# First full kernel for the gated cross-attention and FFN block: a five-engine, hand-synchronised software pipeline with split-float32r scores

A Trainium2 kernel in raw Bass, reviewed for correctness before it was run.

## The reference

~~~python
import numpy as np
import jax
import jax.numpy as jnp
def _softmax(x, axis=-1):
    return jax.nn.softmax(x, axis=axis)
def _gelu(x):
    return jax.nn.gelu(x, approximate=True)
def _silu(x):
    return jax.nn.silu(x)
def _sigmoid(x):
    return jax.nn.sigmoid(x)
def _layernorm(x, axis=-1, eps=1e-05):
    m = jnp.mean(x, axis=axis, keepdims=True)
    v = jnp.var(x, axis=axis, keepdims=True)
    return (x - m) / jnp.sqrt(v + eps)
def _scatter_add(tgt, idx, src, axis=0):
    return tgt.at[idx].add(src)
def _segment_sum(src, seg, n):
    return jax.ops.segment_sum(src, seg, n)
kernel_name = 'mk_flamingo_gated_d1_seqx_r8_68d43a'
def setup_inputs(seed: int=0):
    np.random.seed(seed)
    _w = jnp.asarray
    def _rec_inputs():
        import jax
        import jax.numpy as jnp
        _rk = jax.random.key(seed)
        x = -0.0002928 + 1 * jax.random.normal(jax.random.fold_in(_rk, 1), (32, 128, 128), jnp.float32)
        _lenS = 128 - jax.random.randint(jax.random.fold_in(_rk, 7), (32,), 0, max(1, 128 // 4) + 1, jnp.int32)
        _lenS2 = 128 - jax.random.randint(jax.random.fold_in(_rk, 8), (32,), 0, max(1, 128 // 4) + 1, jnp.int32)
        _ctx_1024P = jax.random.normal(jax.random.fold_in(_rk, 11), (32, 16, 128), jnp.float32)
        _ctx_1024c = jax.random.dirichlet(jax.random.fold_in(_rk, 511), 0.3 * jnp.ones((16,), jnp.float32), (32, 128))
        _ctx_1024t = jnp.einsum('bsk,bkd->bsd', _ctx_1024c, _ctx_1024P)
        _ctx_1024t = _ctx_1024t * jax.lax.rsqrt(jnp.mean(jnp.square(_ctx_1024t)) + 1e-12) * 0.953939
        ctx_1024 = -1.39393e-06 + 0.999914 * (_ctx_1024t + 0.3 * jax.random.normal(jax.random.fold_in(_rk, 611), (32, 128, 128), jnp.float32))
        _g = jax.random.normal(jax.random.fold_in(_rk, 9001), (2, 1), jnp.float32)
        _g = jnp.sign(_g) * jnp.maximum(jnp.abs(_g), 1.0) + (_g == 0) * 1.0
        g_xattn = _g[0]
        g_ffn = _g[1]
        return (x, ctx_1024, g_xattn, g_ffn)
    x, ctx_1024, g_xattn, g_ffn = _rec_inputs()
    def _L0_xattn_setup():
        import jax, jax.numpy as jnp
        import numpy as np
        DIM = 128
        N_HEADS = 16
        HEAD_DIM = DIM // N_HEADS
        B, N, M = (2, 256, 256)
        key = jax.random.key(seed)
        ks = jax.random.split(key, 10)
        s = 1.0 / np.sqrt(DIM)
        return {'x1': jax.random.normal(ks[0], (B, N, DIM), dtype=jnp.float32), 'x2': jax.random.normal(ks[1], (B, M, DIM), dtype=jnp.float32), 'Wq': jax.random.normal(ks[2], (DIM, DIM), dtype=jnp.float32) * s, 'bq': jnp.zeros((DIM,), dtype=jnp.float32), 'Wk': jax.random.normal(ks[3], (DIM, DIM), dtype=jnp.float32) * s, 'bk': jnp.zeros((DIM,), dtype=jnp.float32), 'Wv': jax.random.normal(ks[4], (DIM, DIM), dtype=jnp.float32) * s, 'bv': jnp.zeros((DIM,), dtype=jnp.float32), 'Wo': jax.random.normal(ks[5], (DIM, DIM), dtype=jnp.float32) * s, 'bo': jnp.zeros((DIM,), dtype=jnp.float32)}
    _L0_xattn_all = _L0_xattn_setup()
    _L0_xattn_in = {k: v for k, v in _L0_xattn_all.items() if k in ('Wq', 'bq', 'Wk', 'bk', 'Wv', 'bv', 'Wo', 'bo')}
    del _L0_xattn_all
    def _L0_ffn_setup():
        import jax, jax.numpy as jnp
        import numpy as np
        DIM = 128
        HIDDEN = 384
        SCALE = 1.0 / 127.0
        def _dequant(w_int, dtype):
            return w_int.astype(dtype) * jnp.asarray(SCALE, dtype)
        key = jax.random.key(seed)
        k_x, k_g, k_u, k_d = jax.random.split(key, 4)
        x = jax.random.normal(k_x, (4, 256, DIM), dtype=jnp.float32)
        w_gate = jax.random.randint(k_g, (HIDDEN, DIM), -127, 128, dtype=jnp.int32)
        w_up = jax.random.randint(k_u, (HIDDEN, DIM), -127, 128, dtype=jnp.int32)
        w_down = jax.random.randint(k_d, (DIM, HIDDEN), -127, 128, dtype=jnp.int32)
        return {'x': x, 'w_gate': w_gate, 'w_up': w_up, 'w_down': w_down}
    _L0_ffn_all = _L0_ffn_setup()
    _L0_ffn_in = {k: v for k, v in _L0_ffn_all.items() if k in ('w_gate', 'w_up', 'w_down')}
    del _L0_ffn_all
    return {'x': x, 'ctx_1024': ctx_1024, 'g_xattn': g_xattn, 'g_ffn': g_ffn, 'L0_xattn_Wq': _L0_xattn_in['Wq'], 'L0_xattn_bq': _L0_xattn_in['bq'], 'L0_xattn_Wk': _L0_xattn_in['Wk'], 'L0_xattn_bk': _L0_xattn_in['bk'], 'L0_xattn_Wv': _L0_xattn_in['Wv'], 'L0_xattn_bv': _L0_xattn_in['bv'], 'L0_xattn_Wo': _L0_xattn_in['Wo'], 'L0_xattn_bo': _L0_xattn_in['bo'], 'L0_ffn_w_gate': _L0_ffn_in['w_gate'], 'L0_ffn_w_up': _L0_ffn_in['w_up'], 'L0_ffn_w_down': _L0_ffn_in['w_down']}
def reference(x, ctx_1024, g_xattn, g_ffn, L0_xattn_Wq, L0_xattn_bq, L0_xattn_Wk, L0_xattn_bk, L0_xattn_Wv, L0_xattn_bv, L0_xattn_Wo, L0_xattn_bo, L0_ffn_w_gate, L0_ffn_w_up, L0_ffn_w_down):
    import jax
    import jax.numpy as jnp
    def _L0_xattn_ref(x1, x2, Wq, bq, Wk, bk, Wv, bv, Wo, bo):
        import jax, jax.numpy as jnp
        import numpy as np
        DIM = 128
        N_HEADS = 16
        HEAD_DIM = DIM // N_HEADS
        B, N, M = (2, 256, 256)
        b, n, _ = x1.shape
        m = x2.shape[1]
        q = x1 @ Wq.T + bq
        k = x2 @ Wk.T + bk
        v = x2 @ Wv.T + bv
        q = q.reshape(b, n, N_HEADS, HEAD_DIM).transpose(0, 2, 1, 3)
        k = k.reshape(b, m, N_HEADS, HEAD_DIM).transpose(0, 2, 1, 3)
        v = v.reshape(b, m, N_HEADS, HEAD_DIM).transpose(0, 2, 1, 3)
        scale = 1.0 / jnp.sqrt(jnp.asarray(HEAD_DIM, dtype=q.dtype))
        scores = jnp.einsum('bhnd,bhmd->bhnm', q, k) * scale
        attn = jax.nn.softmax(scores, axis=-1)
        o = jnp.einsum('bhnm,bhmd->bhnd', attn, v)
        o = o.transpose(0, 2, 1, 3).reshape(b, n, DIM)
        return o @ Wo.T + bo
    def _L0_ffn_ref(x, w_gate, w_up, w_down):
        import jax, jax.numpy as jnp
        import numpy as np
        DIM = 128
        HIDDEN = 384
        SCALE = 1.0 / 127.0
        def _dequant(w_int, dtype):
            return w_int.astype(dtype) * jnp.asarray(SCALE, dtype)
        wg = _dequant(w_gate, x.dtype)
        wu = _dequant(w_up, x.dtype)
        wd = _dequant(w_down, x.dtype)
        gate = jnp.einsum('bsd,hd->bsh', x, wg)
        up = jnp.einsum('bsd,hd->bsh', x, wu)
        h = jax.nn.silu(gate) * up
        return jnp.einsum('bsh,dh->bsd', h, wd)
    x = x + jnp.tanh(g_xattn[0]) * _L0_xattn_ref(_layernorm(x, axis=-1), ctx_1024, L0_xattn_Wq, L0_xattn_bq, L0_xattn_Wk, L0_xattn_bk, L0_xattn_Wv, L0_xattn_bv, L0_xattn_Wo, L0_xattn_bo)
    x = x + jnp.tanh(g_ffn[0]) * _L0_ffn_ref(_layernorm(x, axis=-1), L0_ffn_w_gate, L0_ffn_w_up, L0_ffn_w_down)
    return x
_drawn_inputs = setup_inputs
def setup_inputs(seed=0):
    import zlib
    import numpy as np
    out = dict(_drawn_inputs(seed))
    spreads = {'L0_xattn_bq': (0.0, 0.31),
     'L0_xattn_bk': (0.0, 0.8),
     'L0_xattn_bv': (0.0, 0.1),
     'L0_xattn_bo': (0.0, 0.1)}
    factors = {}
    for name, (base, spread) in spreads.items():
        noise = np.random.default_rng([zlib.crc32(name.encode()), seed]).standard_normal(out[name].shape)
        drawn = base * np.exp(spread * noise) if base else spread * noise
        out[name] = jnp.asarray(drawn.astype(out[name].dtype))
    for name, factor in factors.items():
        out[name] = (out[name] * factor).astype(out[name].dtype)
    return out
~~~

## The kernel

A first version; none has passed the check yet.

The kernel runs layernorm, 16-head cross-attention, the tanh-gated residual and the gated FFN for 32 sequences, two per block, as one software pipeline over five instruction streams. Queries and keys are split into high and low float32r parts, stacked on 96 partitions and spread by DMA into block-diagonal "wide" operands, so that one matmul scores four heads. Scores are computed twice: once to find row maxima, and once transposed, with the negated maximum added by a bf16 selector matmul before Exp. A ones column in V yields the softmax denominators, and counting semaphores with closed-form targets let the middle steps run in a hardware loop.

~~~python
from contextlib import ExitStack
import concourse.bass as bass
from concourse import mybir
F32 = mybir.dt.float32
F32R = mybir.dt.float32r
BF16 = mybir.dt.bfloat16
I32 = mybir.dt.int32
ALU = mybir.AluOpType
ACT = mybir.ActivationFunctionType
AX = mybir.AxisListType.X
D = 128
S = 128
HD = 8
GRP = 4
HPG = 4
HEADS = GRP * HPG
ROWS = HPG * HD
NSLOT = 3
KROWS = NSLOT * ROWS
SEQ = 2
T = SEQ * S
HID_T = 3
PAIRS = HEADS // 2
VW = HD + 1
EPS = 1e-5
W_SCALE = 1.0 / 127.0
SCORE_SCALE = float(HD) ** -0.5
DMA = 16
Q_SLOTS = ("hi", "hi", "lo")
K_SLOTS = ("hi", "lo", "hi")
class Step:
    def __init__(self, i, p, blocks):
        self.i, self.p, self.blocks = i, p, blocks
        self.n = 2 * i + p
    def block(self, k):
        return 2 * self.i + (self.p + k)
    def par(self, k):
        return (self.p + k) % 2
    def half(self, k):
        return self.i + (self.p + k) // 2
    def has(self, k):
        return not isinstance(self.n, int) or 0 <= self.n + k < self.blocks
def build(nc, x, ctx_in, g_xattn, g_ffn, Wq, bq, Wk, bk, Wv, bv, Wo, bo, w_gate, w_up, w_down, out):
    NB = x.shape[0] // SEQ
    x_v = x.rearrange("(n b) t c -> n t b c", b=SEQ)
    c_v = ctx_in.rearrange("(n b) t c -> n t b c", b=SEQ)
    out_v = out.rearrange("(n b) t c -> n t b c", b=SEQ)
    with ExitStack() as stack:
        def sb(name, shape, dt=F32):
            return stack.enter_context(nc.sbuf_tensor(name, shape, dt))
        totals = {}
        def sem(name, total):
            s = stack.enter_context(nc.semaphore(name))
            totals[s] = total
            return s
        def wait(eng, s, count):
            if isinstance(count, int):
                count = min(count, totals[s])
                if count <= 0:
                    return
            eng.wait_ge(s, count)
        w_nat = sb("w_nat", [D, 4, D])
        gu_int = sb("gu_int", [D, 2, HID_T, D], I32)
        dn_int = sb("dn_int", [D, HID_T, D], I32)
        gu_nat = sb("gu_nat", [D, 2, HID_T, D])
        dn_nat = sb("dn_nat", [D, HID_T, D])
        wqT, wkT, wvT, woT = (sb(n, [D, D]) for n in ("wqT", "wkT", "wvT", "woT"))
        guT = sb("guT", [D, 2, HID_T, D])
        dnT = sb("dnT", [D, HID_T, D])
        ident = sb("ident", [D, D])
        ident_bf = sb("ident_bf", [D, D], BF16)
        head_sel = sb("head_sel", [D, HEADS, D], BF16)
        b_row = sb("b_row", [1, 2, D])
        b_row_p = sb("b_row_p", [1, 2, D])
        b_col = sb("b_col", [D, 2])
        one = sb("one", [1, 1])
        bv_col = sb("bv_col", [D, 1])
        bv_wide = sb("bv_wide", [D, D])
        bo_all = sb("bo_all", [D, D])
        gates = sb("gates", [D, 2])
        tanh_x = sb("tanh_x", [D, 1])
        tanh_f = sb("tanh_f", [D, 1])
        out_bias = sb("out_bias", [D, D])
        neg_half = sb("neg_half", [D, SEQ])
        x_in = sb("x_in", [S, 2, SEQ, D])
        c_in = sb("c_in", [S, 2, SEQ, D])
        x_res = sb("x_res", [S, 2, SEQ, D])
        stats = sb("stats", [S, 2, SEQ, 6])
        mean_var = sb("mean_var", [S, 2, SEQ, 2])
        var_eps = sb("var_eps", [S, 2, SEQ])
        rstd = sb("rstd", [S, 2, SEQ])
        xn = sb("xn", [S, SEQ, D])
        xcT = sb("xcT", [D, 2, T])
        nat = {(w, part): sb(f"{w}_{part}", [D, T], F32R) for w in "qk" for part in ("hi", "lo")}
        plain = {w: sb(f"{w}_plain", [KROWS, 2, GRP, T], F32R) for w in "qk"}
        wide = {w: sb(f"{w}_wide", [KROWS, 2, GRP, HPG, T], F32R) for w in "qk"}
        v_ones = sb("v_ones", [S, 2, SEQ, HEADS, VW])
        neg_max = sb("neg_max", [S, 2, HEADS])
        neg_max_bf = sb("neg_max_bf", [S, 2, HEADS], BF16)
        neg_max_T = sb("neg_max_T", [D, SEQ, S], BF16)
        probs = sb("probs", [S, 2, HPG * S])
        o_raw = sb("o_raw", [D, 2, 2, S])
        o_inv = sb("o_inv", [S, 2, 2, GRP])
        o_tok = sb("o_tok", [S, D])
        oT = sb("oT", [D, S])
        x1 = sb("x1", [S, 2, SEQ, D])
        xn2 = sb("xn2", [S, SEQ, D])
        xn2T = sb("xn2T", [D, T])
        th = sb("th", [D, T])
        gated = sb("gated", [D, T])
        hT = sb("hT", [D, HID_T, T])
        x2 = sb("x2", [S, 2, SEQ, D])
        def bank(name):
            return stack.enter_context(nc.psum_tensor(name, [128, 512], F32))
        ps_a = [bank("ps_a0"), bank("ps_a1")]
        ps_b = [bank("ps_b0"), bank("ps_b1")]
        ps_o = bank("ps_o")
        ps_t = bank("ps_t")
        ps_g = bank("ps_g")
        ps_m = bank("ps_m")
        ps_t_bf = ps_t[:, :].bitcast(BF16)
        BT = NB * SEQ
        w_attn_in = sem("w_attn_in", 4 * DMA)
        w_ffn_in = sem("w_ffn_in", 3 * DMA)
        small_in = sem("small_in", 6 * DMA)
        x_loaded = [sem(f"x_loaded{i}", NB // 2 * DMA) for i in range(2)]
        c_loaded = [sem(f"c_loaded{i}", NB // 2 * DMA) for i in range(2)]
        res_loaded = [sem(f"res_loaded{i}", NB // 2 * DMA) for i in range(2)]
        PL, WD = NSLOT * GRP * DMA, HPG * DMA
        plain_landed = {w: sem(f"{w}_plain_landed", NB * PL) for w in "qk"}
        wide_landed = {w: sem(f"{w}_wide_landed", NB * WD) for w in "qk"}
        stored = [sem(f"stored{i}", NB // 2 * DMA) for i in range(2)]
        ident_set = sem("ident_set", 3)
        cleared = {"k": sem("k_cleared", 2), "q": sem("q_cleared", 2)}
        rows_set = sem("rows_set", 3)
        consts_set = sem("consts_set", 6)
        ffn_w_f32 = sem("ffn_w_f32", 2)
        tanh_ready = sem("tanh_ready", 2)
        attn_w_turned = sem("attn_w_turned", 1)
        attn_w_ready = sem("attn_w_ready", 5)
        bias_summed = sem("bias_summed", 1)
        bias_ready = sem("bias_ready", 1)
        ffn_w_turned = sem("ffn_w_turned", 1)
        gu_w_ready = sem("gu_w_ready", 2)
        dn_w_ready = sem("dn_w_ready", 1)
        a_done = sem("a_done", BT * GRP)
        b_done = sem("b_done", BT * GRP)
        av_done = sem("av_done", BT * GRP)
        max_turned = sem("max_turned", BT)
        o_turned = sem("o_turned", BT)
        otok_turned = sem("otok_turned", BT)
        proj_done = sem("proj_done", BT)
        gu_done = sem("gu_done", NB * HID_T)
        down_done = sem("down_done", BT)
        v_done = sem("v_done", NB)
        xc_turned = sem("xc_turned", NB)
        qk_done = sem("qk_done", NB)
        xn2_turned = sem("xn2_turned", NB)
        max_T_ready = sem("max_T_ready", BT)
        exp_done = sem("exp_done", BT * GRP)
        o_raw_ready = sem("o_raw_ready", BT)
        oT_ready = sem("oT_ready", BT)
        v_ready = sem("v_ready", NB)
        xcT_ready = sem("xcT_ready", NB)
        hi_ready = {w: sem(f"{w}_hi_ready", NB) for w in "qk"}
        xn2T_ready = sem("xn2T_ready", NB)
        th_ready = sem("th_ready", NB * HID_T)
        max_done = sem("max_done", BT * GRP)
        max_hi = sem("max_hi", BT)
        max_split = sem("max_split", BT)
        lo_ready = {w: sem(f"{w}_lo_ready", NB) for w in "qk"}
        stats_done = [sem("stats1_done", BT), sem("stats2_done", BT)]
        mean_var_done = [sem("mean_var1_done", BT), sem("mean_var2_done", BT)]
        var_ready = [sem("var1_ready", NB), sem("var2_ready", NB)]
        gated_done = sem("gated_done", NB * HID_T)
        h_ready = sem("h_ready", NB * HID_T)
        o_inv_done = sem("o_inv_done", 2 * BT)
        o_tok_ready = sem("o_tok_ready", 2 * BT)
        x1_ready = sem("x1_ready", BT)
        x2_ready = sem("x2_ready", BT)
        rstd_done = [sem("rstd1_done", NB), sem("rstd2_done", NB)]
        centred = [sem("centred1", NB), sem("centred2", NB)]
        xn_ready = sem("xn_ready", NB)
        xn2_ready = sem("xn2_ready", NB)
        res_ready = sem("res_ready", NB)
        def run(eng, step, first, last, loop_first, loop_last):
            for n in range(first, loop_first):
                step(Step(n // 2, n % 2, NB))
            with eng.Fori(loop_first // 2, (loop_last + 1) // 2) as i:
                for p in range(2):
                    step(Step(i, p, NB))
            for n in range(loop_last + 1, last + 1):
                step(Step(n // 2, n % 2, NB))
        FIRST, LAST = -2, NB + 1
        LOOP_FIRST, LOOP_LAST = 2, NB - 3
        block = stack.enter_context(nc.Block())
        @block.sync
        def _(sp):
            def load_inputs(st, k):
                n, p = st.block(k), st.par(k)
                wait(sp, xn_ready, n - 1)
                sp.dma_start(x_in[:, p], x_v[n]).then_inc(x_loaded[p], DMA)
                wait(sp, xc_turned, n - 1)
                sp.dma_start(c_in[:, p], c_v[n]).then_inc(c_loaded[p], DMA)
            def step(st):
                n, p = st.n, st.p
                if st.has(0):
                    wait(sp, x1_ready, SEQ * (n - 1))
                    sp.dma_start(x_res[:, p], x_v[st.block(0)]).then_inc(res_loaded[p], DMA)
                if st.has(3):
                    load_inputs(st, 3)
                if st.has(-2):
                    wait(sp, x2_ready, SEQ * (n - 1))
                    sp.dma_start(out_v[st.block(-2)], x2[:, p]).then_inc(stored[p], DMA)
                if st.has(2):
                    for w, slots in (("k", K_SLOTS), ("q", Q_SLOTS)):
                        wait(sp, a_done, 8 * (n + 1))
                        wait(sp, b_done, 8 * (n + 1))
                        wait(sp, hi_ready[w], n + 3)
                        wait(sp, lo_ready[w], n + 3)
                        for slot, part in enumerate(slots):
                            for g in range(GRP):
                                sp.dma_start(plain[w][ROWS * slot:ROWS * (slot + 1), p, g, :].bitcast(F32),
                                             nat[w, part][ROWS * g:ROWS * (g + 1), :].bitcast(F32)
                                             ).then_inc(plain_landed[w], DMA)
                        if isinstance(n, int) and n < 0:
                            wait(sp, cleared[w], n + 3)
                        wait(sp, plain_landed[w], PL * (n + 3))
                        for j in range(HPG):
                            sp.dma_start(wide[w][j:KROWS:HPG, p, :, j, :].bitcast(F32),
                                         plain[w][j:KROWS:HPG, p, :, :].bitcast(F32)
                                         ).then_inc(wide_landed[w], DMA)
            load_inputs(Step(-1, 1, NB), 1)
            sp.dma_start(w_nat[:, 0, :], Wq).then_inc(w_attn_in, DMA)
            sp.dma_start(w_nat[:, 1, :], Wk).then_inc(w_attn_in, DMA)
            sp.dma_start(w_nat[:, 2, :], Wv).then_inc(w_attn_in, DMA)
            sp.dma_start(w_nat[:, 3, :], Wo).then_inc(w_attn_in, DMA)
            sp.dma_start(b_row[:, 0, :], bq.unsqueeze(0)).then_inc(small_in, DMA)
            sp.dma_start(b_row[:, 1, :], bk.unsqueeze(0)).then_inc(small_in, DMA)
            sp.dma_start(bv_col[:, :], bv.unsqueeze(1)).then_inc(small_in, DMA)
            sp.dma_start(bo_all[:, :], bo.partition_broadcast(D)).then_inc(small_in, DMA)
            sp.dma_start(gates[:, 0:1], g_xattn.partition_broadcast(D)).then_inc(small_in, DMA)
            sp.dma_start(gates[:, 1:2], g_ffn.partition_broadcast(D)).then_inc(small_in, DMA)
            sp.dma_start(gu_int[:, 0], w_gate.rearrange("(t p) d -> p t d", p=D)).then_inc(w_ffn_in, DMA)
            sp.dma_start(gu_int[:, 1], w_up.rearrange("(t p) d -> p t d", p=D)).then_inc(w_ffn_in, DMA)
            sp.dma_start(dn_int[:, :, :], w_down.rearrange("p (t d) -> p t d", t=HID_T)).then_inc(w_ffn_in, DMA)
            run(sp, step, FIRST, LAST, LOOP_FIRST, LOOP_LAST - 2)
            for p in range(2):
                sp.wait_ge(stored[p], NB // 2 * DMA)
        @block.gpsimd
        def _(pool):
            def normalise(which, src, dst, ready, n):
                wait(pool, var_ready[which], n + 1)
                pool.tensor_tensor(rstd[:, which, :], var_eps[:, which, :], neg_half[:, :],
                                   ALU.pow).then_inc(rstd_done[which], 1)
                wait(pool, rstd_done[which], n + 1)
                pool.tensor_tensor(dst[:, :, :], src,
                                   mean_var[:, which, :, 0].unsqueeze(2).to_broadcast([S, SEQ, D]),
                                   ALU.subtract).then_inc(centred[which], 1)
                wait(pool, centred[which], n + 1)
                pool.tensor_tensor(dst[:, :, :], dst[:, :, :],
                                   rstd[:, which, :].unsqueeze(2).to_broadcast([S, SEQ, D]),
                                   ALU.mult).then_inc(ready, 1)
            def step(st):
                n = st.n
                if st.has(0):
                    wait(pool, res_loaded[st.par(0)], DMA * (st.half(0) + 1))
                    pool.tensor_tensor(x_res[:, st.p], x_res[:, st.p],
                                       out_bias[:, :].unsqueeze(1).to_broadcast([S, SEQ, D]),
                                       ALU.add).then_inc(res_ready, 1)
                if st.has(2):
                    wait(pool, xc_turned, n + 2)
                    normalise(0, x_in[:, st.par(2)], xn, xn_ready, st.block(2))
                if st.has(-1):
                    wait(pool, xn2_turned, n - 1)
                    normalise(1, x1[:, st.par(-1)], xn2, xn2_ready, st.block(-1))
            pool.memset(ident[:, :], 0.0).then_inc(ident_set, 1)
            pool.wait_ge(ident_set, 1)
            pool.affine_select(out=ident[:, :], in_=ident[:, :], compare_op=ALU.not_equal, fill=1.0, base=0,
                               pattern=[[-1, D]], channel_multiplier=1).then_inc(ident_set, 1)
            pool.memset(neg_half[:, :], -0.5).then_inc(ident_set, 1)
            pool.wait_ge(ident_set, 3)
            pool.memset(wide["q"][:, 0].bitcast(F32), 0.0).then_inc(cleared["q"], 1)
            step(Step(-1, 0, NB))
            pool.memset(wide["q"][:, 1].bitcast(F32), 0.0).then_inc(cleared["q"], 1)
            step(Step(-1, 1, NB))
            pool.wait_ge(bias_ready, 1)
            run(pool, step, 0, LAST, LOOP_FIRST, LOOP_LAST)
        @block.vector
        def _(dve):
            def moments(which, src, m, used):
                wait(dve, used, m)
                for b in range(SEQ):
                    dve.bn_stats(stats[:, which, b, :], src[:, b, :]).then_inc(stats_done[which], 1)
                wait(dve, stats_done[which], SEQ * (m + 1))
                dve.wait_ge(consts_set, 6)
                for b in range(SEQ):
                    dve.bn_aggr(mean_var[:, which, b, :], stats[:, which, b, :]).then_inc(mean_var_done[which], 1)
                wait(dve, mean_var_done[which], SEQ * (m + 1))
                dve.tensor_scalar(var_eps[:, which, :], mean_var[:, which, :, 1], EPS, None,
                                  ALU.add).then_inc(var_ready[which], 1)
            def step(st):
                n, p = st.n, st.p
                for u in range(8):
                    b, g = u // GRP, u % GRP
                    if st.has((b + 1) // SEQ):
                        nxt = 2 * n + b + 1
                        a = GRP * nxt + g
                        wait(dve, a_done, a + 1)
                        if g == 0:
                            wait(dve, max_split, nxt - 1)
                        dve.tensor_reduce(neg_max[:, 1 - b, g * HPG:(g + 1) * HPG],
                                          ps_a[u % 2][:, :].rearrange("p (j k) -> p j k", j=HPG),
                                          AX, ALU.max, negate=True).then_inc(max_done, 1)
                        if g == GRP - 1:
                            wait(dve, max_done, a + 1)
                            wait(dve, max_turned, nxt)
                            dve.tensor_copy(neg_max_bf[:, 0, :], neg_max[:, 1 - b, :]).then_inc(max_hi, 1)
                            wait(dve, max_hi, nxt + 1)
                            dve.tensor_tensor(neg_max_bf[:, 1, :], neg_max[:, 1 - b, :], neg_max_bf[:, 0, :],
                                              ALU.subtract).then_inc(max_split, 1)
                    if u < HID_T and st.has(-2):
                        c = HID_T * (n - 2) + u
                        wait(dve, th_ready, c + 1)
                        wait(dve, h_ready, c)
                        dve.scalar_tensor_tensor(out=gated[:, :], in0=th[:, :], scalar=1.0, in1=ps_g[:, 0:T],
                                                 op0=ALU.add, op1=ALU.mult).then_inc(gated_done, 1)
                        wait(dve, gated_done, c + 1)
                        wait(dve, down_done, SEQ * (n - 2))
                        dve.tensor_tensor(hT[:, u, :], gated[:, :], ps_g[:, T:2 * T],
                                          ALU.mult).then_inc(h_ready, 1)
                    if u == 2 and st.has(2):
                        wait(dve, x_loaded[st.par(2)], DMA * (st.half(2) + 1))
                        moments(0, x_in[:, st.par(2)], n + 2, xn_ready)
                    if g == 1 and st.has(b - 1):
                        t = 2 * n + b - 1
                        wait(dve, o_turned, t + 1)
                        wait(dve, o_tok_ready, 2 * t)
                        o_v = ps_t[:, :].rearrange("p (r i c w) -> p r i c w", r=2, i=2, c=GRP)
                        tok_v = o_tok[:, :].rearrange("p (r c i d) -> p r c i d", r=2, c=GRP, i=2)
                        for i in range(2):
                            dve.reciprocal(o_inv[:, i], o_v[:, :, i, :, VW * i + HD]).then_inc(o_inv_done, 1)
                        wait(dve, o_inv_done, 2 * t + 2)
                        wait(dve, otok_turned, t)
                        for i in range(2):
                            dve.tensor_tensor(tok_v[:, :, :, i, :], o_v[:, :, i, :, VW * i:VW * i + HD],
                                              o_inv[:, i].unsqueeze(3).to_broadcast([S, 2, GRP, HD]),
                                              ALU.mult).then_inc(o_tok_ready, 1)
                    if u == 7 and st.has(2):
                        wait(dve, hi_ready["k"], n + 3)
                        wait(dve, hi_ready["q"], n + 3)
                        for w, c in (("k", 1), ("q", 0)):
                            wait(dve, plain_landed[w], PL * (n + 2))
                            dve.scalar_tensor_tensor(out=nat[w, "lo"][:, :], in0=ps_g[:, T * c:T * (c + 1)],
                                                     scalar=b_col[:, c:c + 1],
                                                     in1=nat[w, "hi"][:, :].bitcast(F32),
                                                     op0=ALU.add, op1=ALU.subtract).then_inc(lo_ready[w], 1)
                    if g == 3 and st.has(b - 1):
                        t = 2 * n + b - 1
                        pt, bt = st.par(b - 1), 1 - b
                        wait(dve, proj_done, t + 1)
                        wait(dve, res_ready, st.block(b - 1) + 1)
                        wait(dve, x2_ready, t - 3)
                        dve.tensor_tensor(x1[:, pt, bt, :], ps_m[:, 0:D], x_res[:, pt, bt, :],
                                          ALU.add).then_inc(x1_ready, 1)
                    if u == 4 and st.has(-1):
                        wait(dve, x1_ready, SEQ * n)
                        moments(1, x1[:, st.par(-1)], n - 1, xn2_ready)
                    if u in (4, 5) and st.has(-2):
                        s = u - 4
                        wait(dve, down_done, SEQ * (n - 2) + s + 1)
                        wait(dve, stored[p], DMA * st.half(-2))
                        dve.tensor_tensor(x2[:, p, s, :], ps_m[:, 0:D], x1[:, p, s, :],
                                          ALU.add).then_inc(x2_ready, 1)
            dve.memset(one[:, :], 1.0).then_inc(consts_set, 1)
            dve.memset(ps_o[:, :], 0.0).then_inc(consts_set, 1)
            dve.memset(v_ones[:, :, :, :, :], 1.0).then_inc(consts_set, 1)
            dve.memset(neg_max_T[:, :, :], 0.0).then_inc(consts_set, 1)
            dve.wait_ge(ident_set, 2)
            dve.tensor_copy(ident_bf[:, :], ident[:, :]).then_inc(consts_set, 1)
            dve.wait_ge(consts_set, 5)
            dve.tensor_tensor(head_sel[:, :, :], ident_bf[:, 0:HEADS].unsqueeze(2).to_broadcast([D, HEADS, D]),
                              ident_bf[:, HEADS:2 * HEADS].unsqueeze(2).to_broadcast([D, HEADS, D]),
                              ALU.add).then_inc(consts_set, 1)
            dve.wait_ge(small_in, 6 * DMA)
            for w in range(2):
                dve.tensor_copy(b_row_p[:, w, :].rearrange("p (g d j) -> p g j d", g=GRP, d=HD),
                                b_row[:, w, :].rearrange("p (g j d) -> p g j d", g=GRP, d=HD)
                                ).then_inc(rows_set, 1)
            dve.tensor_copy(bv_wide[:, :], bv_col[:, 0:1].to_broadcast([D, D])).then_inc(rows_set, 1)
            dve.memset(wide["k"][:, 0].bitcast(F32), 0.0).then_inc(cleared["k"], 1)
            dve.wait_ge(attn_w_turned, 1)
            dve.wait_ge(tanh_ready, 2)
            for w, wT in enumerate((wqT, wkT)):
                dve.tensor_copy(wT[:, :].rearrange("p (g d j) -> p g j d", g=GRP, d=HD),
                                ps_g[:, D * w:D * (w + 1)].rearrange("p (g j d) -> p g j d", g=GRP, d=HD)
                                ).then_inc(attn_w_ready, 1)
            dve.tensor_copy(wvT[:, :], ps_g[:, 2 * D:3 * D]).then_inc(attn_w_ready, 1)
            dve.tensor_scalar(woT[:, :], ps_g[:, 3 * D:4 * D], tanh_x[:, :], None, ALU.mult).then_inc(attn_w_ready, 1)
            dve.tensor_copy(b_col[:, :], ps_m[:, 0:2]).then_inc(attn_w_ready, 1)
            dve.wait_ge(bias_summed, 1)
            dve.scalar_tensor_tensor(out=out_bias[:, :], in0=bo_all[:, :], scalar=tanh_x[:, :], in1=ps_a[0][:, 0:D],
                                     op0=ALU.mult, op1=ALU.add).then_inc(bias_ready, 1)
            step(Step(-1, 0, NB))
            dve.wait_ge(ffn_w_turned, 1)
            dve.tensor_scalar(dnT[:, :, :], ps_t[:, 0:HID_T * D].rearrange("p (t d) -> p t d", t=HID_T),
                              tanh_f[:, :], 0.5, ALU.mult, ALU.mult).then_inc(dn_w_ready, 1)
            dve.memset(wide["k"][:, 1].bitcast(F32), 0.0).then_inc(cleared["k"], 1)
            run(dve, step, -1, LAST, LOOP_FIRST, LOOP_LAST)
        @block.scalar
        def _(act):
            def step(st):
                n, p = st.n, st.p
                for u in range(8):
                    b, g = u // GRP, u % GRP
                    seq = 2 * n + b
                    slot = GRP * seq + g
                    t = seq - 1
                    if g == 0 and st.has(0):
                        wait(act, max_turned, seq + 1)
                        wait(act, b_done, GRP * (seq - 1))
                        act.copy(neg_max_T[0:2 * HEADS, b, :], ps_t_bf[0:2 * HEADS, 0:S]).then_inc(max_T_ready, 1)
                    if g == 1 and st.has(b - 1):
                        wait(act, av_done, GRP * (t + 1))
                        wait(act, o_turned, t)
                        act.copy(o_raw[:, :, :, :], ps_o[:, :].rearrange("p (r i q) -> p r i q", r=2, i=2)
                                 ).then_inc(o_raw_ready, 1)
                    if u < HID_T and st.has(-2):
                        c = HID_T * (n - 2) + u
                        wait(act, gu_done, c + 1)
                        wait(act, gated_done, c)
                        act.activation(th[:, :], ps_g[:, 0:T], ACT.Tanh, scale=0.5).then_inc(th_ready, 1)
                    if g == 2 and st.has(b - 1):
                        wait(act, otok_turned, t + 1)
                        wait(act, proj_done, t)
                        act.copy(oT[:, :], ps_t[:, 0:S]).then_inc(oT_ready, 1)
                    if u == 3 and st.has(1):
                        wait(act, v_done, n + 2)
                        wait(act, av_done, 8 * n)
                        act.copy(v_ones[:, st.par(1), :, :, 0:HD],
                                 ps_g[:, 0:T].rearrange("p (b h d) -> p b h d", b=SEQ, h=HEADS)
                                 ).then_inc(v_ready, 1)
                    if u == 6 and st.has(2):
                        wait(act, xc_turned, n + 3)
                        wait(act, v_done, n + 2)
                        wait(act, qk_done, n + 2)
                        act.copy(xcT[:, :, :], ps_g[:, :].rearrange("p (w t) -> p w t", w=2)).then_inc(xcT_ready, 1)
                    if u == 7 and st.has(2):
                        wait(act, qk_done, n + 3)
                        for w, c in (("k", 1), ("q", 0)):
                            wait(act, plain_landed[w], PL * (n + 2))
                            act.activation(nat[w, "hi"][:, :], ps_g[:, T * c:T * (c + 1)], ACT.Identity,
                                           bias=b_col[:, c:c + 1]).then_inc(hi_ready[w], 1)
                    if u == 7 and st.has(-1):
                        wait(act, xn2_turned, n)
                        wait(act, gu_done, HID_T * (n - 1))
                        act.copy(xn2T[:, :], ps_t[:, 0:T]).then_inc(xn2T_ready, 1)
                    if st.has(0):
                        wait(act, b_done, slot + 1)
                        wait(act, av_done, slot - 1)
                        act.activation(probs[:, u % 2, :], ps_b[u % 2][:, :], ACT.Exp,
                                       scale=SCORE_SCALE).then_inc(exp_done, 1)
            act.wait_ge(small_in, 6 * DMA)
            act.activation(tanh_x[:, :], gates[:, 0:1], ACT.Tanh).then_inc(tanh_ready, 1)
            act.activation(tanh_f[:, :], gates[:, 1:2], ACT.Tanh).then_inc(tanh_ready, 1)
            act.wait_ge(w_ffn_in, 3 * DMA)
            act.activation(gu_nat[:, :, :, :], gu_int[:, :, :, :], ACT.Copy, scale=W_SCALE).then_inc(ffn_w_f32, 1)
            act.activation(dn_nat[:, :, :], dn_int[:, :, :], ACT.Copy, scale=W_SCALE).then_inc(ffn_w_f32, 1)
            act.wait_ge(consts_set, 6)
            act.wait_ge(attn_w_ready, 5)
            step(Step(-1, 0, NB))
            act.wait_ge(ffn_w_turned, 1)
            for w in range(2):
                act.copy(guT[:, w, :, :], ps_b[w][:, 0:HID_T * D].rearrange("p (t d) -> p t d", t=HID_T)
                         ).then_inc(gu_w_ready, 1)
            run(act, step, -1, LAST, LOOP_FIRST, LOOP_LAST)
        @block.tensor
        def _(pe):
            def values(n, b, g, par):
                seq = SEQ * n + b
                wait(pe, exp_done, GRP * seq + g + 1)
                if g == 0:
                    wait(pe, o_raw_ready, seq)
                    wait(pe, v_ready, n + 1)
                for jj in range(2):
                    pair = 2 * g + jj
                    r, c = pair // GRP, pair % GRP
                    mm = pe.matmul(ps_o[32 * c:32 * c + 2 * VW, r * 2 * S:(r + 1) * 2 * S],
                                   v_ones[:, par, b, 2 * pair:2 * pair + 2, :],
                                   probs[:, g % 2, jj * 2 * S:(jj + 1) * 2 * S], start=True, stop=True)
                mm.then_inc(av_done, 1)
            def step(st):
                n, p = st.n, st.p
                for u in range(8):
                    b, g = u // GRP, u % GRP
                    seq = 2 * n + b
                    slot = GRP * seq + g
                    t = seq - 1
                    kb = (b + 1) // SEQ
                    if st.has(kb):
                        a = slot + GRP
                        nb, pp = 1 - b, st.par(kb)
                        if u == GRP:
                            wait(pe, plain_landed["q"], PL * (st.block(kb) + 1))
                            wait(pe, wide_landed["k"], WD * (st.block(kb) + 1))
                        wait(pe, max_done, a - 1)
                        pe.matmul(ps_a[u % 2][:, :], plain["q"][:, pp, g, nb * S:(nb + 1) * S],
                                  wide["k"][:, pp, g, :, nb * S:(nb + 1) * S],
                                  start=True, stop=True).then_inc(a_done, 1)
                    if st.has(0):
                        if u == 0:
                            wait(pe, plain_landed["k"], PL * (n + 1))
                            wait(pe, wide_landed["q"], WD * (n + 1))
                        wait(pe, exp_done, slot - 1)
                        pe.matmul(ps_b[u % 2][:, :], plain["k"][:, p, g, b * S:(b + 1) * S],
                                  wide["q"][:, p, g, :, b * S:(b + 1) * S],
                                  start=True, stop=False, skip_group_check=True)
                        if g == 0:
                            wait(pe, max_split, seq + 1)
                            wait(pe, xn2T_ready, n - 1)
                            wait(pe, oT_ready, 2 * n - 1 + b)
                            pe.transpose(ps_t_bf[0:2 * HEADS, 0:S],
                                         neg_max_bf[:, :, :].rearrange("p w h -> p (w h)"),
                                         ident_bf[:, :]).then_inc(max_turned, 1)
                    if u < HID_T and st.has(-2):
                        c = HID_T * (n - 2) + u
                        wait(pe, xn2T_ready, n - 1)
                        wait(pe, lo_ready["q"], n + 2)
                        wait(pe, h_ready, c)
                        for w in range(2):
                            mm = pe.matmul(ps_g[:, T * w:T * (w + 1)], guT[:, w, u, :], xn2T[:, :],
                                           start=True, stop=True)
                        mm.then_inc(gu_done, 1)
                    if u == 3 and st.has(1):
                        wait(pe, xcT_ready, n + 2)
                        wait(pe, lo_ready["q"], n + 2)
                        wait(pe, h_ready, HID_T * (n - 1))
                        for s in range(SEQ):
                            mm = pe.matmul(ps_g[:, D * s:D * (s + 1)], xcT[:, 1, S * s:S * (s + 1)], wvT[:, :],
                                           start=True, stop=True)
                        mm.then_inc(v_done, 1)
                    if u in (4, 5) and st.has(-2):
                        s = u - 4
                        wait(pe, h_ready, HID_T * (n - 1))
                        wait(pe, x1_ready, SEQ * n)
                        wait(pe, x2_ready, SEQ * (n - 2) + s)
                        for c in range(HID_T):
                            mm = pe.matmul(ps_m[:, 0:D], hT[:, c, S * s:S * (s + 1)], dnT[:, c, :],
                                           start=(c == 0), stop=(c == HID_T - 1))
                        mm.then_inc(down_done, 1)
                    if g == 1 and st.has(b - 1):
                        wait(pe, o_raw_ready, t + 1)
                        wait(pe, max_T_ready, seq + 1)
                        for r in range(2):
                            for i in range(2):
                                mm = pe.transpose(ps_t[:, (2 * r + i) * S:(2 * r + i + 1) * S], o_raw[:, r, i, :],
                                                  ident[:, :])
                        mm.then_inc(o_turned, 1)
                    if g == 2 and st.has(b - 1):
                        wait(pe, o_tok_ready, 2 * (t + 1))
                        pe.transpose(ps_t[:, 0:S], o_tok[:, :], ident[:, :]).then_inc(otok_turned, 1)
                    if u == 6 and st.has(2):
                        wait(pe, xn_ready, n + 3)
                        wait(pe, c_loaded[st.par(2)], DMA * (st.half(2) + 1))
                        wait(pe, v_ready, n + 2)
                        wait(pe, h_ready, HID_T * (n - 1))
                        for s in range(SEQ):
                            pe.transpose(ps_g[:, S * s:S * (s + 1)], xn[:, s, :], ident[:, :])
                            mm = pe.transpose(ps_g[:, T + S * s:T + S * (s + 1)], c_in[:, st.par(2), s, :],
                                              ident[:, :])
                        mm.then_inc(xc_turned, 1)
                    if g == 3 and st.has(b - 1):
                        wait(pe, oT_ready, t + 1)
                        wait(pe, x1_ready, t)
                        wait(pe, x2_ready, SEQ * (n - 2 + b))
                        pe.matmul(ps_m[:, 0:D], oT[:, :], woT[:, :], start=True, stop=True).then_inc(proj_done, 1)
                    if u == 7 and st.has(2):
                        wait(pe, xcT_ready, n + 3)
                        pe.matmul(ps_g[:, 0:T], wqT[:, :], xcT[:, 0, :], start=True, stop=True)
                        pe.matmul(ps_g[:, T:2 * T], wkT[:, :], xcT[:, 1, :], start=True, stop=True
                                  ).then_inc(qk_done, 1)
                    if u == 7 and st.has(-1):
                        wait(pe, xn2_ready, n)
                        wait(pe, oT_ready, 2 * n + 1)
                        for s in range(SEQ):
                            mm = pe.transpose(ps_t[:, S * s:S * (s + 1)], xn2[:, s, :], ident[:, :])
                        mm.then_inc(xn2_turned, 1)
                    if u == 0 and st.has(-1):
                        values(n - 1, 1, GRP - 1, st.par(-1))
                    elif u > 0 and st.has(0):
                        values(n, (u - 1) // GRP, (u - 1) % GRP, p)
                    if st.has(0):
                        wait(pe, max_T_ready, seq + 1)
                        for j in range(HPG):
                            mm = pe.matmul(ps_b[u % 2][:, S * j:S * (j + 1)], head_sel[:, HPG * g + j, :],
                                           neg_max_T[:, b, :], start=False, stop=(j == HPG - 1),
                                           skip_group_check=True)
                        mm.then_inc(b_done, 1)
            pe.wait_ge(ident_set, 2)
            pe.wait_ge(w_attn_in, 4 * DMA)
            for w in range(4):
                pe.transpose(ps_g[:, D * w:D * (w + 1)], w_nat[:, w, :], ident[:, :])
            pe.wait_ge(rows_set, 3)
            pe.wait_ge(consts_set, 6)
            for w in range(2):
                mm = pe.matmul(ps_m[:, w:w + 1], b_row_p[0:1, w, :], one[0:1, 0:1], start=True, stop=True)
            mm.then_inc(attn_w_turned, 1)
            pe.wait_ge(attn_w_ready, 5)
            pe.matmul(ps_a[0][:, 0:D], bv_wide[:, :], woT[:, :], start=True, stop=True).then_inc(bias_summed, 1)
            step(Step(-1, 0, NB))
            pe.wait_ge(ffn_w_f32, 2)
            for t in range(HID_T):
                for w in range(2):
                    pe.transpose(ps_b[w][:, D * t:D * (t + 1)], gu_nat[:, w, t, :], ident[:, :])
                mm = pe.transpose(ps_t[:, D * t:D * (t + 1)], dn_nat[:, t, :], ident[:, :])
            mm.then_inc(ffn_w_turned, 1)
            pe.wait_ge(bias_ready, 1)
            step(Step(-1, 1, NB))
            pe.wait_ge(gu_w_ready, 2)
            pe.wait_ge(dn_w_ready, 1)
            run(pe, step, 0, LAST, LOOP_FIRST, LOOP_LAST)
INPUTS = ["x", "ctx_1024", "g_xattn", "g_ffn", "L0_xattn_Wq", "L0_xattn_bq", "L0_xattn_Wk", "L0_xattn_bk",
          "L0_xattn_Wv", "L0_xattn_bv", "L0_xattn_Wo", "L0_xattn_bo", "L0_ffn_w_gate", "L0_ffn_w_up",
          "L0_ffn_w_down"]
def kernel(**inputs):
    import numpy as np
    import concourse.bacc as bacc
    from concourse.bass_utils import run_bass_kernel_spmd
    nc = bacc.Bacc("TRN2", target_bir_lowering=False, num_devices=1)
    arrays, args = {}, []
    for name in INPUTS:
        a = np.ascontiguousarray(inputs[name])
        arrays[f"in_{name}"] = a
        args.append(nc.dram_tensor(f"in_{name}", a.shape, mybir.dt.from_np(a.dtype), kind="ExternalInput").ap())
    shape = arrays["in_x"].shape
    out = nc.dram_tensor("out_x", shape, F32, kind="ExternalOutput").ap()
    build(nc, *args, out)
    result = run_bass_kernel_spmd(nc, [arrays], core_ids=[0])
    return result.results[0]["out_x"]
~~~

## The check

The check is the build for the chip, then a run in the instruction-level simulator with its race detector on. The run must end, and the outputs must be finite and agree with the reference within bounds. The ways it can end:

A. it passes
B. a data race: two accesses to the same memory (SBUF, PSUM or DRAM) that nothing orders, a PSUM bank conflict among them
C. a semaphore race: a wait that different increments can meet, or an increment or clear that is not ordered with a wait and can change what the wait sees
D. deadlock or hang: instructions wait on each other for ever, whether the build finds the cycle, the simulator stops, or the run times out
E. NaN or inf turns up in an output or on the way
F. wrong values: finite, but they differ from the reference by more than the check allows
G. a read of memory that was never written or still holds another tile's data, or an access out of bounds
H. the build refuses the kernel: no space, an operand or instruction that the hardware rules do not allow, or a check of the builder such as low-precision accumulation
I. the chip stops the program with an error

## The review, before the run

**Loop bounds and counts.** NB is 16. Compute streams loop over n = 2..13, so `has(2)` reaches block 15 and `has(-2)` starts at block 0. The sync stream loops over 2..11, so `has(3)` stops at 14 inside the loop. Symbolic counts never go negative (`t - 3` is 0 at n=2), and unrolled counts are clipped by `totals`.

**PSUM banks.**
- `ps_a` and `ps_b` alternate; `max_done, a - 1` and `exp_done, slot - 1` free the bank used two slots earlier.
- `ps_g` passes through gate/up, V, transposes and QK. Each writer waits for the last reader (`h_ready`, `v_ready`, `xcT_ready`, `lo_ready["q"]`). Vector waits for both `hi_ready` counts, so Scalar and Vector do not read the bank together.
- `ps_t` passes max → o → o_tok → xn2, guarded by `max_T_ready`, `o_tok_ready`, `oT_ready` and `xn2T_ready`. At n=16 no max transpose runs, but the gate matmul at u=0 waits for `xn2T_ready`.
- `ps_m` alternates between projection and down; `x1_ready` and `x2_ready` targets match.
- `ps_o` is zeroed first, so the 14 unwritten rows per quadrant are finite.

**SBUF reuse.** `x1` (`x2_ready, t - 3`), `neg_max`, `v_ones` (`av_done, 8 * n`), `probs`, `nat`, `plain`, `hT` and `x2` were checked; each overwrite follows its last reader. Same-engine read-after-write cases have waits.

**Deadlock.** Tracing u=0..7 across the streams, including the prologue and n=14..17, shows no cycle.

**Values.** The head permutation `(g d j)`, hi/lo slots, pair layout, bias folding and the 0.5·tanh scaling agree with the reference. SBUF use is about 140 KB per partition, and PSUM takes eight banks.

**DMA semaphores, the risky part.** The Trainium skill's page "DMA: Bandwidth & Descriptors" warns that two DMAs in flight on one semaphore can satisfy a wait before the earlier one has fully landed. `x_loaded`, `c_loaded`, `res_loaded` and `stored` are split by parity, so only one transfer is outstanding on each. `plain_landed` is one semaphore per operand, but sync waits for each full batch (`PL * (n + 3)`) before going on.

`wide_landed[w]` has neither protection: there is no parity split and no sync wait. Its batches are 4 × 16 = 64.

- For "k", Tensor waits for block n+1 at u=4 of step n. The next k batch needs `hi_ready["k"]`, which follows `qk_done` at u=7 of that step. That is ordered.
- For "q", Tensor waits for block n+1 only at u=0 of step n+1: `wait(pe, wide_landed["q"], WD * (n + 1))` with n advanced by one. Sync issues block n+2's q batch in step n after `a_done` and `b_done` reach 8(n+1), `hi_ready` and `lo_ready` reach n+3, and the plain copies land. Those come from step n or earlier, so, as to the count on `wide_landed["q"]`, none proves that block n+1's q batch landed.

Take n=0. Nothing on `wide_landed["q"]` proves that block 1's four q copies are counted in full when block 2's four start. Tensor's wait for 128 in step 1 can then be met by, for example, 112 from blocks 0 and 1 plus 16 from block 2. In simulated time the older batch has almost a full step to land, so values would probably be right. By ordering alone, different increments can meet the wait. A detector that treats same-queue copies as unordered should report it; one that assumes FIFO completion would not.

**Lesser doubts.** The build might dislike column-tile output at partition 96, float32r operands filled through float32-viewed DMAs, or `pow` on GpSimd.

Least trusted place: the `wide_landed["q"]` count shared by consecutive blocks.

A 0.32, B 0.07, C 0.41, D 0.03, E 0.01, F 0.04, G 0.02, H 0.09, I 0.01

Forecast: C.

## The result

The version failed with a semaphore race.

~~~text
SemaphoreRace: SP (I-149) increments semaphore 111:q_wide_landed from 64 to 80 and is not ordered after PE (I-1992)'s wait for it >= 64, which can be met by SP (I-105) (incremented it to 16), SP (I-106) (incremented it to 32), SP (I-107) (incremented it to 48), SP (I-108) (incremented it to 64) and also by SP (I-106) (incremented it to 32), SP (I-107) (incremented it to 48), SP (I-108) (incremented it to 64) and this update: on hardware the wait may pass after either.
~~~

## The repair

A later version passed the same check. Against the failing version:

~~~diff
--- before.py
+++ after.py
@@ -81,6 +81,7 @@
         tanh_x = sb("tanh_x", [D, 1])
         tanh_f = sb("tanh_f", [D, 1])
         out_bias = sb("out_bias", [D, D])
+        wait_word = sb("wait_word", [1, 1])
         neg_half = sb("neg_half", [D, SEQ])
         x_in = sb("x_in", [S, 2, SEQ, D])
         c_in = sb("c_in", [S, 2, SEQ, D])
@@ -127,8 +128,8 @@
         c_loaded = [sem(f"c_loaded{i}", NB // 2 * DMA) for i in range(2)]
         res_loaded = [sem(f"res_loaded{i}", NB // 2 * DMA) for i in range(2)]
         PL, WD = NSLOT * GRP * DMA, HPG * DMA
-        plain_landed = {w: sem(f"{w}_plain_landed", NB * PL) for w in "qk"}
-        wide_landed = {w: sem(f"{w}_wide_landed", NB * WD) for w in "qk"}
+        plain_landed = {w: [sem(f"{w}_plain_landed{i}", NB // 2 * PL) for i in range(2)] for w in "qk"}
+        wide_landed = {w: [sem(f"{w}_wide_landed{i}", NB // 2 * WD) for i in range(2)] for w in "qk"}
         stored = [sem(f"stored{i}", NB // 2 * DMA) for i in range(2)]
         ident_set = sem("ident_set", 3)
         cleared = {"k": sem("k_cleared", 2), "q": sem("q_cleared", 2)}
@@ -222,14 +223,14 @@
                             for g in range(GRP):
                                 sp.dma_start(plain[w][ROWS * slot:ROWS * (slot + 1), p, g, :].bitcast(F32),
                                              nat[w, part][ROWS * g:ROWS * (g + 1), :].bitcast(F32)
-                                             ).then_inc(plain_landed[w], DMA)
+                                             ).then_inc(plain_landed[w][p], DMA)
                         if isinstance(n, int) and n < 0:
                             wait(sp, cleared[w], n + 3)
-                        wait(sp, plain_landed[w], PL * (n + 3))
+                        wait(sp, plain_landed[w][p], PL * (st.half(2) + 1))
                         for j in range(HPG):
                             sp.dma_start(wide[w][j:KROWS:HPG, p, :, j, :].bitcast(F32),
                                          plain[w][j:KROWS:HPG, p, :, :].bitcast(F32)
-                                         ).then_inc(wide_landed[w], DMA)
+                                         ).then_inc(wide_landed[w][p], DMA)
             load_inputs(Step(-1, 1, NB), 1)
             sp.dma_start(w_nat[:, 0, :], Wq).then_inc(w_attn_in, DMA)
             sp.dma_start(w_nat[:, 1, :], Wk).then_inc(w_attn_in, DMA)
@@ -293,7 +294,7 @@
                 for b in range(SEQ):
                     dve.bn_stats(stats[:, which, b, :], src[:, b, :]).then_inc(stats_done[which], 1)
                 wait(dve, stats_done[which], SEQ * (m + 1))
-                dve.wait_ge(consts_set, 6)
+                dve.memset(wait_word[:, :], 0.0)
                 for b in range(SEQ):
                     dve.bn_aggr(mean_var[:, which, b, :], stats[:, which, b, :]).then_inc(mean_var_done[which], 1)
                 wait(dve, mean_var_done[which], SEQ * (m + 1))
@@ -350,7 +351,7 @@
                         wait(dve, hi_ready["k"], n + 3)
                         wait(dve, hi_ready["q"], n + 3)
                         for w, c in (("k", 1), ("q", 0)):
-                            wait(dve, plain_landed[w], PL * (n + 2))
+                            wait(dve, plain_landed[w][st.par(1)], PL * (st.half(1) + 1))
                             dve.scalar_tensor_tensor(out=nat[w, "lo"][:, :], in0=ps_g[:, T * c:T * (c + 1)],
                                                      scalar=b_col[:, c:c + 1],
                                                      in1=nat[w, "hi"][:, :].bitcast(F32),
@@ -448,7 +449,7 @@
                     if u == 7 and st.has(2):
                         wait(act, qk_done, n + 3)
                         for w, c in (("k", 1), ("q", 0)):
-                            wait(act, plain_landed[w], PL * (n + 2))
+                            wait(act, plain_landed[w][st.par(1)], PL * (st.half(1) + 1))
                             act.activation(nat[w, "hi"][:, :], ps_g[:, T * c:T * (c + 1)], ACT.Identity,
                                            bias=b_col[:, c:c + 1]).then_inc(hi_ready[w], 1)
                     if u == 7 and st.has(-1):
@@ -501,16 +502,16 @@
                         a = slot + GRP
                         nb, pp = 1 - b, st.par(kb)
                         if u == GRP:
-                            wait(pe, plain_landed["q"], PL * (st.block(kb) + 1))
-                            wait(pe, wide_landed["k"], WD * (st.block(kb) + 1))
+                            wait(pe, plain_landed["q"][pp], PL * (st.half(kb) + 1))
+                            wait(pe, wide_landed["k"][pp], WD * (st.half(kb) + 1))
                         wait(pe, max_done, a - 1)
                         pe.matmul(ps_a[u % 2][:, :], plain["q"][:, pp, g, nb * S:(nb + 1) * S],
                                   wide["k"][:, pp, g, :, nb * S:(nb + 1) * S],
                                   start=True, stop=True).then_inc(a_done, 1)
                     if st.has(0):
                         if u == 0:
-                            wait(pe, plain_landed["k"], PL * (n + 1))
-                            wait(pe, wide_landed["q"], WD * (n + 1))
+                            wait(pe, plain_landed["k"][p], PL * (st.half(0) + 1))
+                            wait(pe, wide_landed["q"][p], WD * (st.half(0) + 1))
                         wait(pe, exp_done, slot - 1)
                         pe.matmul(ps_b[u % 2][:, :], plain["k"][:, p, g, b * S:(b + 1) * S],
                                   wide["q"][:, p, g, :, b * S:(b + 1) * S],
~~~

## Which parts matter

Each of these was run through the same check:

- only the part of the repair at lines 84 to 84 (from `neg_half = sb("neg_half", [D, SEQ])`) of the failing version: failed with a semaphore race, as before

## Why

**The fault.** The Sync engine fills `wide["q"]` with four copies per block, each ending in `.then_inc(wide_landed[w], DMA)`. One semaphore per operand counts all 16 blocks, and one batch is `WD` = 4 × 16 = 64. The Sync engine never waits on `wide_landed`. The only wait on the q count is on Tensor, at u=0: `wait(pe, wide_landed["q"], WD * (n + 1))`.

**Placing the message.** A wait for 64 is that line at n=0, which is meant for block 0. The increment from 64 to 80 is the fifth on this semaphore. It is therefore the j=0 copy of block 1, issued in Sync's step n=-1, where the `has(2)` branch handles block n+2.

**What Sync waits for before that copy.**
- The targets `8 * (n + 1)` on `a_done` and `b_done` are 0 at n=-1, so `wait` returns without waiting.
- `hi_ready["q"]` and `lo_ready["q"]` must reach 2. They follow Tensor's `qk_done` at u=7 of step -1.
- `cleared["q"]` must reach 2, and the plain copies of block 1 must have landed.
- Earlier in the same step come the matching k waits and the two load waits on `xn_ready` and `xc_turned`; they do not concern the count of the q wide copies.

All of these can hold before Tensor reaches u=0 of step 0, and none shows the detector that the increments of block 0's four wide copies landed. The count can then reach 64 in more than one way. One is I-105 to I-108, which is the whole of block 0. Another is I-106 to I-108 (48) plus I-149 (16), without the increment of I-105. These are the two sets the tool lists.

The pattern repeats in each later step up to n=13, the last that issues a batch: block n+1's count is waited for in step n+1, while block n+2's batch starts in step n.

**What removes it.** `wide_landed` becomes a pair indexed by parity. The increment becomes `wide_landed[w][p]`, and the Tensor wait becomes `wait(pe, wide_landed["q"][p], WD * (st.half(0) + 1))`. Block 1 now counts on the other semaphore.

The next batch on block n's semaphore is block n+2's, issued in step n after `b_done` reaches 8(n+1). Tensor makes the last eight of those `b_done` increments after its u=0 wait of step n. The wait can therefore be met only by the intended copies. This is a cure by ordering; it does not merely silence the check.

**What is not needed for this message.**
- The k half of `wide_landed`: Tensor waits at u=4 of step n, and Sync's next k batch needs `hi_ready["k"]`, which follows u=7 of that step.
- `plain_landed`: Sync already waited for each full batch (`PL * (n + 3)`) before issuing the next, so no second set of increments could meet a wait. Its hunks on Vector, Scalar, Tensor and Sync restate the same conditions per parity.

Both points rest on reading the code. A repair of the q count alone was not run.

- The declaration `wait_word = sb("wait_word", [1, 1])` was run alone and failed as before.
- Replacing `dve.wait_ge(consts_set, 6)` with `dve.memset(wait_word[:, :], 0.0)` does not touch `wide_landed`. It was not run by itself, and its purpose is not shown.

**A smaller repair (not run).** Before the q wide copies, make Sync wait until `wide_landed["q"]` reaches `WD * (n + 2)`, so that the previous batch has landed before a new one starts.

**Not settled.** The tool printed one race. Whether the `plain_landed` split or the memset was needed for some further complaint is not shown. Nor is it shown whether the simulated outputs would have been correct.

## On a chip

The Trainium skill's page "DMA: Bandwidth & Descriptors" reports stale data on trn2 when two in-flight DMAs share one semaphore; that this does harm here is not shown. By that page's rule, a copy over 24 partitions would use 12 engines and 4 of its 16 counts would come at once, so the four new copies could add 16 before moving any data. Each older batch has about a step's time to land, and no chip run is shown.

## The review in hindsight

The forecast was right, and it named the semaphore and the mechanism. The deciding step was comparing where Tensor waits with when Sync issues the next batch: for "k", "That is ordered"; for "q", "Tensor waits for block n+1 only at u=0 of step n+1". It also went through the conditions before Sync's copies at that step and found that, as to the count, "none proves that block n+1's q batch landed". Its sum of 112 plus 16 for a wait of 128 is the same arithmetic as the tool's 48 plus 16 for a wait of 64, one block later.

The example starts at n=0, which is a valid instance; the first occurrence is at n=-1. There the `a_done` and `b_done` targets are zero and `wait` drops them, and the one wait added there, on `cleared`, says nothing about block 0's wide copies.

The review left open whether the detector treats copies on one queue as unordered. The message shows that it does so for the increments of these copies.

## What to carry to other kernels

For every DMA semaphore that counts several batches, find what makes the issuer start batch k+1 and check that it follows the wait for batch k. If nothing does, a closed-form target such as `WD * (n + 1)` can be met by later copies while an earlier one is still in flight, even when all come from one queue. Check each operand separately: here, by reading the code, k was ordered and q was not, because Tensor waits for block n+1's k copies in step n and for its q copies in step n+1. Before relying on a split by parity, check that the next batch of the same parity is ordered after the wait.
